# A change to a kernel

A Trainium2 kernel in raw Bass. Each change is traced through the code before it is run; then its result is given, and at the end why.

## The inputs

From the reference program:

~~~python
kernel_name = 'mk_adaln_d1_jaxref_r8_ed8d82'
~~~

The reference program's inputs, by name, type and shape:

~~~text
L0_attn_x: float32 [1, 1024, 256]
L0_attn_Wq: float32 [256, 256]
L0_attn_bq: float32 [256]
L0_attn_Wk: float32 [256, 256]
L0_attn_bk: float32 [256]
L0_attn_Wv: float32 [256, 256]
L0_attn_bv: float32 [256]
L0_attn_Wo: float32 [256, 256]
L0_attn_bo: float32 [256]
L0_attn_slopes: float32 [16]
L0_ffn_router_w: float32 [16, 256]
L0_ffn_expert_bias: float32 [16]
L0_ffn_gate_proj: float32 [16, 256, 224]
L0_ffn_up_proj: float32 [16, 256, 224]
L0_ffn_down_proj: float32 [16, 224, 256]
L0_c: float32 [1, 256]
L0_wmod: float32 [256, 1536]
~~~

## The kernel

This version passes the check below. Parts that the changes do not touch are left out, as marked.

~~~python
from contextlib import ExitStack
import numpy as np
import concourse.bass as bass
from concourse import mybir
F32 = mybir.dt.float32
BF16 = mybir.dt.bfloat16
U32 = mybir.dt.uint32
I32 = mybir.dt.int32
ALU = mybir.AluOpType
ACT = mybir.ActivationFunctionType
AX_X = mybir.AxisListType.X
P = 128
T = 1024
NT = T // P
E = 256
KE = E // P
H = 16
D = E // H
# ... lines 19 to 44 left out
NX = 16
TOPK = 4
INTER = 224
IH = INTER // 2
# ... lines 49 to 55 left out
HALF = P // 2
MAX_TILES = ((T * TOPK + NX * (HALF - 1)) // HALF + 1) // 2
NTAB = MAX_TILES
N_EXP = 2 * MAX_TILES
N_SIZES = T // HALF
LOOP_END = (MAX_TILES - 1) // 4
CODES = np.arange(NT * TOPK)
def host_constants():
# ... lines 64 to 79 left out
    return {
        "ident": np.eye(P, dtype=np.float32),
# ... lines 82 to 89 left out
        "route": np.concatenate([pick] + [np.broadcast_to(r, (P, r.shape[-1])) for r in (
# ... lines 91 to 95 left out
def on_partitions(ap, n):
    return bass.AP(ap.tensor, ap.offset, [[0, n]] + [list(a) for a in ap.ap])
def adaln_block(nc, a, out):
    with ExitStack() as ctx:
# ... lines 100 to 110 left out
        xn_rows = dram("xn_rows", [T, E], F32)
        z_rows = dram("z_rows", [TOPK * T, E], F32)
        w_gu = sb("w_gu", [P, NX, KE, 2 * INTER])
        w_dn = sb("w_dn", [P, NX, 2, E])
        flat_gu = w_gu[:].rearrange("p x k n -> p (x k n)")
        flat_dn = w_dn[:].rearrange("p x k n -> p (x k n)")
# ... lines 117 to 130 left out
        wmod = early([P, KE, 6 * E])
        al_part = early([P, 6, T], BF16)
        xh = early([P, NT, E])
        early = carver(flat_dn)
        w_raw = early([P, 4, KE, E])
        wT = early([P, 4, KE, E])
        al_key = early([P, T])
        gsign = al_key[:, 0:2 * E].rearrange("p (g e) -> p g e", g=2)
        gabs = al_key[:, 2 * E:].rearrange("p (g e) -> p g e", g=2)
        qk_f = early([P, 2, CH])
        qk_r = early([P, 2, CH])
        rw_raw = early([NX, E])
        x_sb = sb("x_sb", [P, NT, E])
        hT = sb("hT", [P, KE, T])
        wo_sb = sb("wo_sb", [P, KE, E])
# ... lines 146 to 148 left out
        modc = sb("modc", [P, 4, KE])
        gates = sb("gates", [P, 2, E])
        qk_bias = sb("qk_bias", [P, 2, KE])
        q_bias_s = sb("q_bias_s", [P, KE])
        v_bias = sb("v_bias", [P, E])
        o_bias = sb("o_bias", [P, E])
# ... lines 155 to 158 left out
        ident = sb("ident", [P, P])
# ... lines 160 to 172 left out
        v_all = sb("v_all", [P, NT, E])
# ... lines 174 to 207 left out
        before = late([P, NT, NX])
# ... lines 209 to 225 left out
        xg = late([P, 4, E])
        xT = late([P, 2, KE, P])
        silu = late([P, 2, INTER])
        hid = late([P, 2, INTER])
        hidT = late([P, 2, 2, P])
        y_sb = late([P, 4, E])
# ... lines 232 to 239 left out
        w_gu2 = k_st[:].rearrange("p c s n -> p (c s n)").bitcast(F32)[:, 0:2 * KE * 2 * INTER].rearrange("p (s n) -> p s n", s=2)
        w_dn2 = q_st[:].rearrange("p s n -> p (s n)").bitcast(F32).rearrange("p (s n) -> p s n", s=2)
# ... lines 242 to 246 left out
        ps = ctx.enter_context(nc.psum_tensor("ps", [P, 8, CH], F32))
# ... lines 248 to 355 left out
        gu_staged = sem("gu_staged")
        dn_staged = sem("dn_staged")
        tab_parts = sem("tab_parts")
        tab_done = sem("tab_done")
        gathered = [sem(f"gathered{s}") for s in range(4)]
        xgT_ready = sem("xgT_ready")
        xT_act = sem("xT_act")
        xT_dve = sem("xT_dve")
        gu_ready = sem("gu_ready")
        silu2_done = sem("silu2_done")
        hid_done = sem("hid_done")
        hidT_ready = sem("hidT_ready")
        hidT_evac = sem("hidT_evac")
        y_ready = sem("y_ready")
        y_evac = sem("y_evac")
        scattered = [sem(f"scattered{s}") for s in range(4)]
# ... lines 372 to 382 left out
            return sum(e == engine for e in emptied_by[:group + 1])
        def wait_emptied(eng, group):
            s = dve_evac if emptied_by[group] == "dve" else act_evac
            eng.wait_ge(s, count(group, emptied_by[group]))
        def settle(eng):
            eng.sem_inc(settled, 1)
        def at(i, c, k=1):
            return k * (4 * i + c)
        def steps(step):
            for c in range(-2, H):
                step(c)
        def maxima(c, p):
            g, q = (c + 1, 6) if p == 0 else (c + 2, 2 * p - 2)
# ... lines 396 to 404 stand in the diff
                                 qk_part[D * first - P * f:D * last - P * f, w, f, part, :])
        def load_rows(eng, t):
            eng.dma_start(z_sb[t], z_rows.rearrange("(p t j) e -> p t j e", t=NT, j=TOPK)[:, t]).then_inc(z_in[t], 16)
        @block.sync
        def _(sp):
            wm = a["wmod"].rearrange("(k p) m -> p k m", p=P)
            for k in range(2):
                sp.dma_start(x_sb[:, 4 * k:4 * k + 4, :],
                             a["x"].rearrange("(t p) e -> p t e", p=P)[:, 4 * k:4 * k + 4, :]).then_inc(x_in[k], 16)
            sp.dma_start(ident[:], a["ident"]).then_inc(ident_in, 16)
            def load_w(n):
                w = a[("Wq", "Wk", "Wv", "Wo")[n]]
                sp.dma_start(w_raw[:, n], w.rearrange("(k p) e -> p k e", p=P)).then_inc(w_in[n], 16)
# ... lines 418 to 420 left out
            sp.dma_start(wmod[:, :, 2 * E:], wm[:, :, 2 * E:]).then_inc(wmod_in[1], 16)
# ... lines 422 to 425 left out
            sp.dma_start(q_st[R_QK:R_QK + R_AL], a["query_rows"].bitcast(BF16).unsqueeze(1).broadcast_to([R_AL, SLOTS, T])).then_inc(rows_in, 16)
            sp.dma_start(k_st[R_QK + R_AL:R_ALL].rearrange("p c s n -> p (c s) n"),
                         a["one_rows"].bitcast(BF16).unsqueeze(1).broadcast_to([R_M, NCH * SLOTS, T])).then_inc(rows_in, 16)
            def store_head(h, w):
                rows, p0 = (q_rows, k_rows)[w], D * h
                for k in range(2):
                    src = (qk_part[p0:p0 + D, 0, 0, 0:2, :] if w == 0 else
                           qk_part[p0:p0 + D, 1, 0, k:k + 1, :].broadcast_to([D, 2, T]))
                    sp.dma_start(rows[h, 2 * D * k:2 * D * k + 2 * D, :].rearrange("(g r) t -> r g t", g=2),
                                 src).then_inc(qk_head[h], 16)
            def store_terms(n, first, last, terms):
                for w in range(2):
                    for g in terms:
                        store_term(sp, w, 0, first, last, g).then_inc(qk_stored[n], 16)
# ... lines 440 to 514 left out
            for s in range(4):
                sp.wait_ge(scattered[s], 16 * len(range(s, MAX_TILES, 4)))
# ... lines 517 to 523 left out
        def _(act):
# ... lines 525 to 530 left out
            act.dma_start(wmod[:, :, 0:2 * E], wm[:, :, 0:2 * E]).then_inc(wmod_in[0], 16)
# ... lines 532 to 536 left out
            act.activation(cond_silu[:], cond[:], ACT.Silu).then_inc(silu_done, 1)
            act.wait_ge(mod_done, 1)
            for ch in range(NCH):
                g = XT + KE * ch
                act.wait_ge(pe_group, g + 1)
                act.activation(hT[:, 0, CH * ch:CH * ch + CH], ps[:, bank_of[g], :], ACT.Identity,
                               bias=modc[:, 0, 0:1], scale=modc[:, 1, 0:1]).then_inc(act_evac, 1)
            def evac_qk(n, g, w, f, ch):
# ... lines 545 to 547 left out
                bias = q_bias_s[:, f:f + 1] if w == 0 else qk_bias[:, 1, f:f + 1]
                act.activation(qk_f[:, n % 2], ps[:, bank_of[g], :], ACT.Identity, bias=bias,
                               scale=D ** -0.5 if w == 0 else 1.0).then_inc(act_evac, 1)
                act.wait_ge(act_evac, count(g, "act"))
                act.copy(qk_part[:, w, f, 0, CH * ch:CH * ch + CH], qk_f[:, n % 2]).then_inc(qk_first, 1)
            def second_part(n, w, f, ch):
                act.wait_ge(qk_rest, n + 1)
                act.copy(qk_part[:, w, f, 1, CH * ch:CH * ch + CH], qk_r[:, n % 2]).then_inc(qk_second, 1)
            def make_bias_t(h):
# ... lines 557 to 559 left out
                for third in range(3):
                    act.activation(bias_t[:, h % 2, w * third:w * third + w], dist[:, w * third:w * third + w], ACT.Identity,
                                   scale=slopes[:, h:h + 1]).then_inc(bias_a_done, 1)
# ... lines 563 to 566 left out
            for w in range(2, 4):
                act.wait_ge(pe_group, WV + w - 1)
                act.copy(wT[:, w].rearrange("p k f -> p (k f)"), ps[:, bank_of[WV + w - 2], :]).then_inc(act_evac, 1)
# ... lines 570 to 573 left out
            act.copy(modc[:, 2:4, :].rearrange("p m k -> p (m k)"), ps[:, bank_of[MODB], 0:2 * KE]).then_inc(raw_mod, 1)
            act.copy(rwT[:], ps[:, bank_of[MODB], 32:32 + KE * NX].rearrange("p (k x) -> p k x", k=KE).unsqueeze(2).broadcast_to([P, KE, 2, NX])).then_inc(act_evac, 1)
            act.wait_ge(pe_group, GATE + 1)
            act.copy(gates[:].rearrange("p g e -> p (g e)"), ps[:, bank_of[GATE], :]).then_inc(act_evac, 1)
            for g in range(4):
                act.wait_ge(pe_group, V0 + g + 1)
                act.copy(v_all[:, 2 * g:2 * g + 2, :].rearrange("p t e -> p (t e)"), ps[:, bank_of[V0 + g], :]).then_inc(act_evac, 1)
# ... lines 581 to 589 left out
            def part_rows(g):
# ... lines 591 to 593 left out
                act.copy(m_f[:], ps_m).then_inc(m_copied, 1)
# ... lines 595 to 615 left out
            def evac_o(h):
# ... lines 617 to 619 left out
                act.copy(o_sb[:, h % 2, :], ps_o).then_inc(o_evac, 1)
# ... lines 621 to 627 left out
            act.copy(attT[P - 2 * D:P, 1, 0:CH], ps_turn[0]).then_inc(att_act, 1)
            root(0)
            act.wait_ge(rstd2_done, 1)
            for t in range(TC):
                act.activation(xn[:, t, :], x_sb[:, t, :], ACT.Identity, bias=shift2[:, t:t + 1],
                               scale=rstd[:, t:t + 1]).then_inc(xn_done[0], 1)
            root(1)
            for g in range(4):
                hf, k = g // KE, g % KE
                act.wait_ge(xnT_ready, g + 1)
                act.activation(hT[:, k, CH * hf:CH * hf + CH], ps[:, 4 + g, :], ACT.Identity,
                               bias=modc[:, 2, k:k + 1], scale=modc[:, 3, k:k + 1]).then_inc(xnT_evac, 1)
            act.wait_ge(lt_ready, 2)
            act.copy(scores_x[:, 1, :], ps[:, 1, 0:P]).then_inc(lt_evac[1], 1)
            call_table(ACT.Exp)
            act.wait_ge(top_shift, 1)
            act.activation(top_e, top_w, ACT.Exp).then_inc(top_exp, 1)
            act.wait_ge(w_top_done, 1)
            for n, t in enumerate(SUM_PE):
# ... lines 647 to 677 stand in the diff
                load_rows(act, t)
        @block.gpsimd
        def _(pool):
            pool.dma_start(al_sign[:], a["alibi_sign"]).then_inc(sign_in, 16)
            pool.dma_start(slope_hc[:], bass.AP(a["slopes"].tensor, a["slopes"].offset, [[1, H], [0, NT], [1, 1]])).then_inc(sign_in, 16)
            pool.dma_start(slopes[:], on_partitions(a["slopes"], P)).then_inc(slopes_in, 16)
            for n, b in enumerate(("bq", "bk")):
                pool.dma_start(qk_bias[:, n, :], a[b].rearrange("(k p) -> p k", p=P), allow_slow_non_contiguous=True).then_inc(consts_in, 16)
            pool.dma_start(v_bias[:], on_partitions(a["bv"], P)).then_inc(consts_in, 16)
            pool.dma_start(o_bias[:], on_partitions(a["bo"], P)).then_inc(consts_in, 16)
            pool.dma_start(x_bias[:], on_partitions(a["expert_bias"], P)).then_inc(late_in, 16)
            pool.dma_start(triangle[:].rearrange("p a b -> p (a b)"), a["triangle"].bitcast(BF16)).then_inc(late_in, 16)
            pool.dma_start(route[:], a["route"]).then_inc(late_in, 16)
# ... lines 691 to 693 left out
            def make_bias_p(h):
                pool.wait_ge(max_used, NT * h - NT)
                pool.tensor_scalar(bias_t[:, h % 2, :], dist[:], slopes[:, h:h + 1], None, ALU.mult).then_inc(bias_p_done, 1)
            def make_bias_d(h):
                if h >= D_SLOTS:
                    pool.wait_ge(exp_done, NU * (h - D_SLOTS + 1))
                pool.tensor_scalar(bias_d[:, h % D_SLOTS, :], dist[:, DIST0:DIST0 + P], slopes[:, h:h + 1], None,
                                   ALU.mult).then_inc(bias_d_done, 1)
# ... lines 702 to 712 left out
            link(pool.tensor_scalar(al_key[:], al_key[:], slope_hc[:, 0:1], None, ALU.mult))
# ... lines 714 to 733 left out
            for g in range(4):
                pool.wait_ge(act_evac, count(V0 + g, "act"))
                last = pool.tensor_tensor(v_all[:, 2 * g:2 * g + 2, :], v_all[:, 2 * g:2 * g + 2, :],
                                          v_bias[:].unsqueeze(1).broadcast_to([P, 2, E]), ALU.add)
# ... lines 738 to 755 left out
            pool.tensor_scalar(modc[:, 3, :], modc[:, 3, :], 1.0, None, ALU.add).then_inc(raw_mod, 1)
            def gate_signs():
                pool.wait_ge(act_evac, count(GATE, "act"))
                link(pool.tensor_scalar(gsign[:], gates[:], 0.0, 2.0, ALU.is_ge, ALU.mult))
                link(pool.tensor_scalar(gsign[:], gsign[:], -1.0, None, ALU.add))
            def gate_sizes():
                link(pool.tensor_tensor(gabs[:], gates[:], gsign[:], ALU.mult))
                link(pool.tensor_scalar(gabs[:], gabs[:], GATE_MIN, None, ALU.max))
            def gate_output():
                link(pool.tensor_tensor(gates[:], gabs[:], gsign[:], ALU.mult))
                pool.wait_ge(act_evac, count(WO, "act"))
                pool.tensor_tensor(wo_sb[:], wT[:, 3], gates[:, 0:1, :].broadcast_to([P, KE, E]), ALU.mult).then_inc(wo_done, 1)
            def add_o_bias():
                link(pool.tensor_tensor(o_bias[:], o_bias[:], gates[:, 0, :], ALU.mult))
                pool.wait_ge(xh_done, NT)
                pool.tensor_tensor(x_sb[:], x_sb[:], o_bias[:].unsqueeze(1).broadcast_to([P, NT, E]), ALU.add).then_inc(xg_done, 1)
            def load_expert(n):
                for half, name in enumerate(("gate_proj", "up_proj")):
                    pool.dma_start(w_gu[:, n:n + 1, :, INTER * half:INTER * half + INTER],
                                   a[name][n:n + 1].rearrange("x (k p) n -> p x k n", p=P)).then_inc(w_done, 16)
                pool.dma_start(w_dn[0:IH, n:n + 1, :, :],
                               a["down_proj"][n:n + 1].rearrange("x (k p) n -> p x k n", p=IH)).then_inc(w_done, 16)
            parts = ((0, P // D), (P // D, H_LOOP))
            def join_sums(k):
                first, last = parts[k]
                for s in range(2):
                    pool.wait_ge(o_stored[s], 16 * last // 2)
                pool.dma_start(sum_c[NT * first:NT * last, :],
                               os_rows[first:last, D, :].rearrange("h (a n) -> h a n", n=P)).then_inc(sums_in, 16)
            def join_heads(k, a, b):
                pool.dma_start(attT[D * a:D * b, k, :], os_rows[parts[k][0] + a:parts[k][0] + b, 0:D, :]).then_inc(att_in, 16)
            def store_inverses(k):
                first, last = parts[k]
                pool.wait_ge(sums_done, k)
                pool.dma_start(inv_rows[first:last].rearrange("h (a n) -> (h a) n", n=P),
                               sum_c[NT * first:NT * last, :]).then_inc(inv_stored, 16)
            def load_inverses(k, a, b):
                pool.wait_ge(inv_stored, 16 * k)
                first = parts[k][0]
                pool.dma_start(inv[D * a:D * b, k, :],
                               inv_rows[first + a:first + b].unsqueeze(1).broadcast_to([b - a, D, T])).then_inc(att_in, 16)
# ... lines 797 to 838 left out
                    load_expert(n)
            def first_expert(c):
                return sum(n < c for n in LOAD_STEPS)
            steps(step)
            pool.wait_ge(att_in, 16 * 4)
            for n in range(len(LOAD_STEPS), NX):
                load_expert(n)
            pool.wait_ge(tab_done, 1)
            pool.wait_ge(xn_stored, 32)
            def gather(n):
                if n >= 4:
                    pool.wait_ge(xgT_ready, n - 3)
                pool.indirect_dma_start(xg[:, n % 4, :], None, xn_rows,
# ... lines 852 to 870 stand in the diff
            dve.memset(table_call[:, 0:1], 1.0).then_inc(preload, 1)
            dve.memset(junk[:], 0.0).then_inc(preload, 1)
            def link(ins):
                chain[0] += 1
                ins.then_inc(dve_chain, 1)
                dve.wait_ge(dve_chain, chain[0])
            for t in range(NT):
                if t % 4 == 0:
                    dve.wait_ge(x_in[t // 4], 16)
                last = dve.bn_stats(stats[:, t, :], x_sb[:, t, :])
            link(last)
            for t in range(NT):
                last = dve.bn_aggr(mv[:, t, :], stats[:, t, :])
            link(last)
            dve.tensor_scalar(std[:], mv[:, :, 1], LN_EPS, None, ALU.add).then_inc(var_done, 1)
            dve.wait_ge(std_done, 1)
            link(dve.reciprocal(rstd[:], std[:]))
            for t in range(NT):
                dve.tensor_scalar(xh[:, t, :], x_sb[:, t, :], mv[:, t, 0:1], rstd[:, t:t + 1],
                                  ALU.subtract, ALU.mult).then_inc(xh_done, 1)
# ... lines 891 to 894 left out
            link(dve.tensor_scalar(al_sign[:], al_sign[:], slope_hc[:, 0:1], None, ALU.mult))
# ... lines 896 to 899 left out
            dve.tensor_copy(al_part[:, 3:6, :].rearrange("p g (j n) -> p g j n", n=P),
                            sign_part[:].unsqueeze(3).broadcast_to([P, 3, NT, P])).then_inc(sign_done, 1)
            dve.wait_ge(pe_group, MODA + 1)
            dve.tensor_copy(modc[:, 0:2, :].rearrange("p m k -> p (m k)"), ps[:, bank_of[MODA], 0:2 * KE]).then_inc(dve_evac, 1)
            dve.wait_ge(dve_evac, MODA + 1)
            dve.tensor_scalar(modc[:, 1, :], modc[:, 1, :], 1.0, None, ALU.add).then_inc(mod_done, 1)
            dve.wait_ge(mod_done, 1)
            for ch in range(NCH):
                g = XT + KE * ch + 1
                dve.wait_ge(pe_group, g + 1)
                dve.tensor_scalar(hT[:, 1, CH * ch:CH * ch + CH], ps[:, bank_of[g], :], modc[:, 1, 1:2], modc[:, 0, 1:2],
                                  ALU.mult, ALU.add).then_inc(dve_evac, 1)
            dve.tensor_copy(cond_bc[:], cond_silu[:].unsqueeze(2).broadcast_to([P, KE, P])).then_inc(bc_done, 1)
            dve.wait_ge(consts_in, 16 * 4)
            dve.tensor_scalar(q_bias_s[:], qk_bias[:, 0, :], D ** -0.5, None, ALU.mult).then_inc(q_bias_done, 1)
# ... lines 915 to 923 left out
            def step(c):
                for p in range(NT // 2):
                    both = maxima(c, p)
                    if both:
                        row_max(*both)
                    if c >= 0:
                        own_tile(c, 2 * p)
                    if both:
                        row_max(both[0], both[1] + 1)
# ... lines 933 to 940 left out
            def row_max(g, q):
# ... lines 942 to 949 left out
                dve.tensor_tensor_reduce(
                    junk[:, n % 2, :], ps_max[n % 2].rearrange("p b n -> p (b n)"), bias_t[:, g % 2, off:off + T], 1.0, -3.0e38,
                    ALU.add, ALU.max, mx[:, g % 2, q:q + 1]).then_inc(max_used, 1)
            def own_tile(c, j):
# ... lines 954 to 958 left out
                dve.tensor_tensor(bank[:, t * P:t * P + P], bank[:, t * P:t * P + P], bias_d[:, c % D_SLOTS, :],
                                  ALU.add).then_inc(own_done, 1)
# ... lines 961 to 963 left out
            def spread_inverses():
# ... lines 965 to 967 left out
                dve.tensor_tensor(inv[r, 0, :].rearrange("p (a n) -> p a n", a=NT), sum_c[r, :].unsqueeze(1).broadcast_to([P // 2, NT, P]),
                                  row_part.unsqueeze(2).broadcast_to([P // 2, NT, P]), ALU.mult).then_inc(spread_done, 1)
            def normalise_first():
                dve.wait_ge(att_in, 16 * 2)
                dve.wait_ge(inv_ready, 1)
                dve.tensor_tensor(attT[:, 0, :], attT[:, 0, :], ps[:, 2:4, :].rearrange("p b n -> p (b n)"),
                                  ALU.mult).then_inc(att_done, 1)
            def normalise_last(h):
# ... lines 976 to 978 left out
                dve.tensor_tensor(attn_l[:, :, :, n:n + D], ps_ot[:, :, :, 0:D],
                                  rsum[:].unsqueeze(3).broadcast_to([P, 2, G, D]), ALU.mult).then_inc(att_last, 1)
            def normalise(rows, k):
                dve.tensor_tensor(attT[rows, k, :], attT[rows, k, :], inv[rows, k, :], ALU.mult).then_inc(att_done, 1)
# ... lines 983 to 989 left out
            def residual(t):
                dve.wait_ge(y1_ready, t + 1)
                dve.tensor_tensor(x_sb[:, t, :], ps[:, y1_banks[t % 4], 0:E], x_sb[:, t, :], ALU.add).then_inc(x2_done, 1)
                dve.wait_ge(x2_done, t + 1)
                dve.bn_stats(stats[:, t, :], x_sb[:, t, :]).then_inc(stats_done, 1)
            def variance(hf):
# ... lines 996 to 999 left out
                dve.tensor_scalar(std[:, TC * hf:TC * hf + TC], mv[:, TC * hf:TC * hf + TC, 1], LN_EPS, None,
                                  ALU.add).then_inc(var2_done, 1)
# ... lines 1002 to 1008 left out
            dve.scalar_tensor_tensor(out=shift2, in0=mv[:, 0:TC, 0], scalar=-1.0, in1=rstd[:, 0:TC],
                                     op0=ALU.mult, op1=ALU.mult).then_inc(rstd2_done, 1)
# ... lines 1011 to 1015 left out
            for t in range(TC, NT):
                dve.tensor_scalar(xn[:, t, :], x_sb[:, t, :], mv[:, t, 0:1], rstd[:, t:t + 1],
                                  ALU.subtract, ALU.mult).then_inc(xn_done[1], 1)
# ... lines 1019 to 1026 left out
            for hf in range(NCH):
                dve.wait_ge(logits_ready, hf + 1)
                link(dve.tensor_tensor(logits[:, TC * hf:TC * hf + TC, :],
                                       ps[:, hf, P:2 * P].rearrange("p (t x) -> p t x", t=TC)[:, :, 0:NX],
                                       x_bias[:].unsqueeze(1).broadcast_to([P, TC, NX]), ALU.add))
# ... lines 1032 to 1039 left out
                link(dve.tensor_tensor(hot[:, r], top_i[:, r].unsqueeze(3).broadcast_to([P, TC, TOPK, NX]),
                                       c_experts.unsqueeze(1).unsqueeze(1).broadcast_to([P, TC, TOPK, NX]), ALU.is_equal))
                link(dve.tensor_tensor(pairs[:, r], hot[:, r, 0:2], hot[:, r, 2:4], ALU.add))
                dve.tensor_tensor(mask[:, r], pairs[:, r, 0], pairs[:, r, 1], ALU.add).then_inc(mask_done, 1)
            dve.tensor_tensor(top_w, top8[:, :, 0:TOPK], top8[:, :, 0:1].broadcast_to([P, NT, TOPK]),
                              ALU.subtract).then_inc(top_shift, 1)
            dve.wait_ge(top_exp, 1)
            link(dve.tensor_reduce(top_s, top_e, AX_X, ALU.add))
            link(dve.reciprocal(top_s, top_s))
            dve.tensor_tensor(top_w, top_e, top_s.unsqueeze(2).broadcast_to([P, NT, TOPK]), ALU.mult).then_inc(w_top_done, 1)
            dve.wait_ge(before_ready, 1)
            counts = ps[:, 3, 0:NX]
            link(dve.tensor_tensor(over, counts.unsqueeze(2).broadcast_to([P, NX, N_SIZES]),
                                   c_sizes.unsqueeze(1).broadcast_to([P, NX, N_SIZES]), ALU.is_gt))
            link(dve.tensor_reduce(n_tiles, over, AX_X, ALU.add))
            dve.memset(starts, 1.0)
            link(dve.tensor_copy(before, ps[:, 2, 0:P].rearrange("p (t x) -> p t x", t=NT)))
            link(dve.tensor_tensor_scan(ends, starts, n_tiles, 0.0, ALU.mult, ALU.add))
            link(dve.tensor_tensor(starts, ends, n_tiles, ALU.subtract))
            link(dve.tensor_scalar(starts, starts, float(HALF), None, ALU.mult))
            link(dve.tensor_tensor(before, before, starts.unsqueeze(1).broadcast_to([P, NT, NX]), ALU.add))
            link(dve.tensor_tensor(hot_a, hot, before.unsqueeze(2).broadcast_to([P, NT, TOPK, NX]), ALU.mult))
            link(dve.tensor_reduce(pos, hot_a, AX_X, ALU.add))
# ... lines 1063 to 1069 left out
            def low(n):
                r = slice(part * n, part * n + part)
                dve.tensor_tensor(hot_lo[:, :, r], lo_b.rearrange("p t j -> p (t j)")[:, r].unsqueeze(1).broadcast_to([P, P, part]),
                                  lo_rep.rearrange("p (s n) -> p s n", n=tab_n)[:, :, r], ALU.is_equal).then_inc(hot_done, 1)
            rep = hi_rep.rearrange("p (s n) -> p s n", n=tab_n)
            dve.tensor_tensor(hot_hi[:, 0], hi_b.rearrange("p t j -> p (t j)").unsqueeze(1).broadcast_to([P, NTAB, tab_n]),
# ... lines 1076 to 1078 left out
            dve.tensor_tensor(hot_hi[:, 1], hot_hi[:, 0], rep[:, NTAB:NTAB + 1].broadcast_to([P, NTAB, tab_n]),
                              ALU.mult).then_inc(hot_done, 1)
            low(1)
            dve.wait_ge(hot_done, 3)
            dve.tensor_scalar(hot_hi[:, 0], hot_hi[:, 0], c_token, None, ALU.mult).then_inc(hot_done, 1)
# ... lines 1084 to 1086 left out
            link(dve.tensor_reduce(exp_f, ended, AX_X, ALU.add))
            dve.tensor_scalar(exp_f, exp_f, float(NX - 1), None, ALU.min).then_inc(exp_col, 1)
            dve.wait_ge(table_ready, 1)
            dve.tensor_copy(tab_f, ps[:, 4, NTAB:2 * NTAB])
            dve.tensor_scalar(tab_e, ps[:, 4, 0:NTAB], 0.0, 2.0 * TOPK * T, ALU.is_equal, ALU.mult).then_inc(tab_parts, 1)
            dve.wait_ge(tab_parts, 1)
            link(dve.scalar_tensor_tensor(out=tab_f, in0=ps[:, 4, 0:NTAB], scalar=float(NT * TOPK), in1=tab_f,
                                          op0=ALU.mult, op1=ALU.add))
            link(dve.scalar_tensor_tensor(out=tab_i[:, :, 1], in0=tab_f, scalar=-float(NT * TOPK), in1=tab_e, op0=ALU.add, op1=ALU.add))
            dve.tensor_scalar(tab_i[:, :, 0], tab_i[:, :, 1], TOPK.bit_length() - 1, T - 1, ALU.logical_shift_right,
                              ALU.bitwise_and).then_inc(tab_done, 1)
            dve.wait_ge(exp_row, 1)
            dve.tensor_copy(exp_i, ps[0:1, 5, 0:N_EXP]).then_inc(exp_known, 1)
            def stage_gate_up(i, c):
                e = dve.value_load(exp_i[0:1, bass.ds(at(i, c, 2) + 1, 1)], min_val=0, max_val=NX - 1)
# ... lines 1102 to 1133 stand in the diff
                    for j in range(TOPK):
                        ins = dve.scalar_tensor_tensor(out=x_sb[:, t, :], in0=z_sb[t][:, j, :], scalar=top_w[:, t, j:j + 1],
                                                       in1=x_sb[:, t, :], op0=ALU.mult, op1=ALU.add)
                        if j < TOPK - 1:
                            link(ins)
                else:
                    n = SUM_PE.index(t)
                    dve.wait_ge(sum_ready, n + 1)
                    ins = dve.tensor_tensor(x_sb[:, t, :], ps[:, n % 4, 0:E], x_sb[:, t, :], ALU.add)
                ins.then_inc(acc_done, 1)
        @block.tensor
        def _(pe):
            def group(g):
# ... lines 1147 to 1150 left out
            def transpose_w(w, g):
                pe.wait_ge(w_in[w], 16)
                b = group(g)
                for k in range(KE):
                    for f in range(KE):
                        last = pe.transpose(b[:, k * E + f * P:k * E + f * P + P],
                                            w_raw[:, w, f, k * P:k * P + P], ident[:])
                last.then_inc(pe_group, 1)
            def modulations(b, first, n):
                for m in range(KE * n):
                    for k in range(KE):
                        o = (KE * first + m) * P
# ... lines 1163 to 1171 left out
            def later_group(n):
                if n == 0:
# ... lines 1174 to 1177 left out
                    for k in range(KE):
                        last = pe.transpose(b[:, 32 + k * NX:32 + k * NX + NX], rw_raw[:, k * P:k * P + P], ident[0:NX, 0:NX])
                    last.then_inc(pe_group, 1)
                elif n == 1:
                    pe.wait_ge(bc_done, 1)
                    b = group(GATE)
                    for n, m in enumerate((2, 5)):
                        for k in range(KE):
                            last = pe.matmul(b[:, n * E:n * E + E], cond_bc[:, k, :], wmod[:, k, m * E:m * E + E],
                                             start=(k == 0), stop=(k == KE - 1))
                    last.then_inc(pe_group, 1)
                else:
                    pe.wait_ge(act_evac, count(WV, "act"))
                    b = group(V0 + n - 2)
                    for half in range(2):
                        t = 2 * (n - 2) + half
                        for k in range(KE):
                            last = pe.matmul(b[:, half * E:half * E + E], hT[:, k, t * P:t * P + P], wT[:, 2, k, :],
# ... lines 1196 to 1208 left out
            for n in range(4):
# ... lines 1210 to 1212 left out
                for t in range(TC):
                    last = pe.transpose(b[:, t * P:t * P + P], xh[:, TC * ch + t, k * P:k * P + P], ident[:])
# ... lines 1215 to 1231 left out
            def step(c):
# ... lines 1233 to 1236 left out
                for p in range(NT // 2):
                    both = maxima(c, p)
                    if both:
                        scores(*both)
                        scores(both[0], both[1] + 1)
# ... lines 1242 to 1272 left out
            def scores_t(c, j, ch):
# ... lines 1274 to 1287 left out
                if own:
                    t = j % TC
                    for g in range(G):
                        last = pe.matmul(ps_st[n % 3][32 * g:32 * g + 32, t * P:t * P + P], ident[:, 32 * g:32 * g + 32],
                                         bias_d[:, c % D_SLOTS, :], start=False, stop=True)
                last.then_inc(st_ready, 1)
            def sum_pv(c, pair):
                if pair == 0:
# ... lines 1296 to 1299 left out
                pe.wait_ge(exp_done, NU * c + 4 * pair + 4)
                for j in (2 * pair, 2 * pair + 1):
# ... lines 1302 to 1305 left out
            def rows_t(g):
# ... lines 1307 to 1311 left out
                pe.transpose(ps_m, mx[:, g % 2, :], ident[:]).then_inc(mT_ready, 1)
# ... lines 1313 to 1325 left out
            def project_o(t, k):
                return pe.matmul(ps[:, y1_banks[t % 4], 0:E], attT[:, k, t * P:t * P + P], wo_sb[:, k, :],
# ... lines 1328 to 1336 left out
            for t in range(NT):
                g, b = t // 2, t % 2
                last = pe.transpose(ps_turn[t // TC][:, t % TC * P:t % TC * P + P], attn_l[:, b, g, :], ident[:])
# ... lines 1340 to 1352 left out
            def turn_xn(hf, k):
                for t in range(TC):
                    last = pe.transpose(ps[:, 4 + KE * hf + k, t * P:t * P + P], xn[:, TC * hf + t, k * P:k * P + P], ident[:])
# ... lines 1356 to 1364 left out
            def turn_route(hf):
                pe.wait_ge(lt_evac[hf], 1)
                pe.transpose(ps[:, hf, P:2 * P], scores_x[:, hf, :], ident[:]).then_inc(logits_ready, 1)
# ... lines 1368 to 1387 left out
            for n in range(tab_n):
                if n % (tab_n // 4) == 0:
                    pe.wait_ge(hot_done, (5, 5, 6, 7)[n // (tab_n // 4)])
                last = pe.matmul(ps[:, 4, 0:2 * NTAB], hot_lo[:, :, n], hot_hi[:, :, :, n], start=(n == 0),
                                 stop=(n == tab_n - 1))
            last.then_inc(table_ready, 1)
            pe.wait_ge(exp_col, 1)
            pe.transpose(ps[0:1, 5, 0:N_EXP], exp_f, ident[0:N_EXP, 0:N_EXP]).then_inc(exp_row, 1)
            keep_warm(WARM_GATHER, 6)
            pe.wait_ge(tab_done, 1)
            pe.wait_ge(exp_known, 1)
            pe.wait_ge(w_done, 16 * 3 * NX)
            def expert(i, c):
# ... lines 1401 to 1454 stand in the diff
                pe.wait_ge(z_in[t], 16)
                if n >= 4:
                    pe.wait_ge(acc_done, SUM_PE[n - 4] + 1)
                for j in range(TOPK):
                    last = pe.matmul(ps[:, n % 4, 0:E], diags[TOPK * n + j], z_sb[t][:, j, :], start=(j == 0),
                                     stop=(j == TOPK - 1))
                last.then_inc(sum_ready, 1)
_INPUTS = {"x": "L0_attn_x", "Wq": "L0_attn_Wq", "Wk": "L0_attn_Wk", "Wv": "L0_attn_Wv", "Wo": "L0_attn_Wo",
           "bq": "L0_attn_bq", "bk": "L0_attn_bk", "bv": "L0_attn_bv", "bo": "L0_attn_bo",
           "slopes": "L0_attn_slopes", "router_w": "L0_ffn_router_w", "expert_bias": "L0_ffn_expert_bias",
           "gate_proj": "L0_ffn_gate_proj", "up_proj": "L0_ffn_up_proj", "down_proj": "L0_ffn_down_proj",
           "c": "L0_c", "wmod": "L0_wmod"}
def kernel(**inputs):
# ... lines 1468 to 1471 left out
    arrays["x"] = arrays["x"].reshape(T, E)
# ... lines 1473 to 1475 left out
    out = nc.dram_tensor("out_0", (T, E), F32, kind="ExternalOutput").ap()
    adaln_block(nc, aps, out)
    r = run_bass_kernel_spmd(nc, [{f"in_{n}": v for n, v in arrays.items()}], core_ids=[0])
    return r.results[0]["out_0"].reshape(1, T, E)
~~~

## The check

Each version is built for the chip and then run in the instruction-level simulator with its race detector on. The run must end, and the outputs must be finite and agree with the reference within bounds. A version can fail by a data race, a semaphore race, a deadlock, NaN or inf, wrong values, a read of memory that it has not written, or a refusal by the build. The simulator fills memory that was never written with NaN and refuses most reads of bytes that still belong to an earlier tile. The race detector takes semaphore waits and drains, with what follows from them, as order. Queue order serves between TensorE's matmuls and transposes, except in the row-tile case below; on another engine it does not order a compute instruction's write after an earlier compute instruction's read, whatever the distance. It also counts as data races, when nothing orders them, two engines on one PSUM bank and 32-partition quadrant, reads included; two matmuls from different row tiles of one tiling mode into one bank and quadrant; and two Pool instructions in which different Q7 cores both read or both write the same 16 partitions, the cores being counted from each operand's start partition. A wait on an engine's compute instruction covers its earlier compute instructions. Most reads of SBUF or PSUM bytes last written under another tensor's name are refused, padding included.

## Change 1, to the kernel above

~~~diff
--- before.py
+++ after.py
@@ -396,9 +396,19 @@
             return (g, q) if 0 <= g < H else None
         def own_unit(j):
             return NCH * j + j // TC
-        def tiles(eng, tile, first, last):
-            for k in range(first, last):
-                tile(0, k)
+        def number(i, c):
+            return 4 * i + c if isinstance(i, int) else None
+        def halved(i, c):
+            return 2 * i + c // 2
+        ROW_BANKS = ((0, 1), (5, 7))
+        def by_pairs(eng, pair, last):
+            for k in range(0, 8, 2):
+                pair(0, k)
+            with eng.Fori(2, LOOP_END) as i:
+                for c in range(0, 4, 2):
+                    pair(i, c)
+            for k in range(4 * LOOP_END, last, 2):
+                pair(LOOP_END, k - 4 * LOOP_END)
         def store_term(eng, w, f, first, last, g):
             rows, part = ((q_rows, Q_PARTS[g]), (k_rows, K_PARTS[g]))[w]
             return eng.dma_start(rows[first:last, D * g:D * g + D, :],
@@ -647,31 +657,45 @@
                 for j in range(TOPK):
                     act.activation(diags[TOPK * n + j], ident[:], ACT.Identity, scale=top_w[:, t, j:j + 1]).then_inc(diag_done, 1)
             call_table(ACT.Silu)
-            def tile(i, c):
-                k = 4 * i + c if isinstance(i, int) else None
-                if k is None or k + 1 < MAX_TILES:
-                    act.wait_ge(xgT_ready, at(i, c + 1) + 1)
-                    if k is None or k + 1 >= 2:
-                        act.wait_ge(gu_ready, at(i, c + 1) - 1)
-                    act.activation(xT[:, (c + 1) % 2, 0, :], ps[:, 0, 0:P], ACT.Identity,
-                                   bias=modc[:, 2, 0:1], scale=modc[:, 3, 0:1]).then_inc(xT_act, 1)
-                if k is None or 0 <= k - 1 < MAX_TILES:
-                    act.wait_ge(hidT_ready, at(i, c - 1) + 1)
-                    if k is None or k - 1 >= 2:
-                        act.wait_ge(y_ready, at(i, c - 1) - 1)
-                    act.copy(hidT[0:IH, (c - 1) % 2], ps[0:IH, 4 + (c - 1) % 2, 0:2 * P].rearrange("p (a n) -> p a n", a=2)).then_inc(hidT_evac, 1)
+            def norm_rows(i, c):
+                k = number(i, c)
+                act.wait_ge(xgT_ready, at(i, c) + 1)
+                if k is None or k >= 2:
+                    act.wait_ge(gu_ready, at(i, c) - 1)
+                act.activation(xT[:, c % 2, 0, :], ps[:, ROW_BANKS[c % 2][0], 0:P], ACT.Identity,
+                               bias=modc[:, 2, 0:1], scale=modc[:, 3, 0:1]).then_inc(xT_act, 1)
+            def copy_hidden(i, c):
+                k = number(i, c)
+                act.wait_ge(hidT_ready, at(i, c) + 2)
+                if k is None or k >= 2:
+                    act.wait_ge(y_ready, at(i, c))
+                act.copy(hidT[0:IH], ps[0:IH, 4, 0:4 * P].rearrange("p (s a n) -> p s a n", s=2, a=2)).then_inc(hidT_evac, 1)
+            def apply_silu(i, c):
+                k = number(i, c)
+                act.wait_ge(gu_ready, at(i, c) + 1)
+                if k is None or k >= 2:
+                    act.wait_ge(hid_done, at(i, c) - 1)
+                act.activation(silu[:, c % 2, :], ps[:, 2 + c % 2, 0:INTER], ACT.Silu).then_inc(silu2_done, 1)
+            def pair(i, c):
+                k = number(i, c)
+                if k is None or k < MAX_TILES:
+                    norm_rows(i, c)
+                    norm_rows(i, c + 1)
+                if k is None or k >= 2:
+                    copy_hidden(i, c - 2)
+                    stage_down(i, c - 2)
+                if k is None or k < MAX_TILES:
+                    apply_silu(i, c)
+                if k is None or k >= 2:
                     stage_down(i, c - 1)
-                if k is None or 0 <= k < MAX_TILES:
-                    act.wait_ge(gu_ready, at(i, c) + 1)
-                    if k is None or k >= 2:
-                        act.wait_ge(hid_done, at(i, c) - 1)
-                    act.activation(silu[:, c % 2, :], ps[:, 2 + c % 2, 0:INTER], ACT.Silu).then_inc(silu2_done, 1)
+                if k is None or k < MAX_TILES:
+                    apply_silu(i, c + 1)
             def stage_down(i, c):
                 e = act.value_load(exp_i[0:1, bass.ds(at(i, c, 2) + 1, 1)], min_val=0, max_val=NX - 1)
                 act.copy(w_dn2[0:IH, c % 2, :], w_dn[0:IH, bass.ds(e, 1)].rearrange("p x k n -> p (x k n)")).then_inc(dn_staged, 1)
             act.wait_ge(exp_known, 1)
             act.wait_ge(w_done, 16 * 3 * NX)
-            tiles(act, tile, -1, MAX_TILES + 1)
+            by_pairs(act, pair, MAX_TILES + 1)
             for s in range(4):
                 act.wait_ge(scattered[s], 16 * len(range(s, MAX_TILES, 4)))
             for t in range(1, NT, 2):
@@ -852,19 +876,19 @@
                                         bass.IndirectOffsetOnAxis(ap=tab_i[:, n, 0:1].bitcast(U32), axis=0),
                                         bounds_check=T - 1, oob_is_err=False).then_inc(gathered[n % 4], 16)
             def scatter(n):
-                pool.wait_ge(y_evac, n + 1)
+                pool.wait_ge(y_evac, n // 2 + 1 + (n == MAX_TILES - 1))
                 pool.indirect_dma_start(z_rows, bass.IndirectOffsetOnAxis(ap=tab_i[:, n, 1:2].bitcast(U32), axis=0),
                                         y_sb[:, n % 4, :], None, bounds_check=TOPK * T - 1,
                                         oob_is_err=False).then_inc(scattered[n % 4], 16)
             for n in range(4):
                 gather(n)
-            for n in range(MAX_TILES):
+            for n in range(0, MAX_TILES + 4, 2):
                 if n + 4 < MAX_TILES:
                     gather(n + 4)
-                if n >= 2:
-                    scatter(n - 2)
-            for n in range(MAX_TILES - 2, MAX_TILES):
-                scatter(n)
+                    gather(n + 5)
+                if n >= 4:
+                    scatter(n - 4)
+                    scatter(n - 3)
         @block.vector
         def _(dve):
             chain = [0]
@@ -1102,32 +1126,52 @@
                 if not isinstance(i, int) or c >= 2:
                     dve.wait_ge(gu_ready, at(i, c) - 1)
                 dve.tensor_copy(w_gu2[:, c % 2, :], w_gu[:, bass.ds(e, 1)].rearrange("p x k n -> p (x k n)")).then_inc(gu_staged, 1)
-            def tile(i, c):
-                k = 4 * i + c if isinstance(i, int) else None
-                if k is None or k + 1 < MAX_TILES:
-                    dve.wait_ge(xgT_ready, at(i, c + 1) + 1)
-                    if k is None or k + 1 >= 2:
-                        dve.wait_ge(gu_ready, at(i, c + 1) - 1)
-                    dve.tensor_scalar(xT[:, (c + 1) % 2, 1, :], ps[:, 1, 0:P], modc[:, 3, 1:2], modc[:, 2, 1:2],
-                                      ALU.mult, ALU.add).then_inc(xT_dve, 1)
-                if k is None or 1 <= k + 1 < MAX_TILES:
+            def norm_rows(i, c):
+                k = number(i, c)
+                dve.wait_ge(xgT_ready, at(i, c) + 1)
+                if k is None or k >= 2:
+                    dve.wait_ge(gu_ready, at(i, c) - 1)
+                dve.tensor_scalar(xT[:, c % 2, 1, :], ps[:, ROW_BANKS[c % 2][1], 0:P], modc[:, 3, 1:2], modc[:, 2, 1:2],
+                                  ALU.mult, ALU.add).then_inc(xT_dve, 1)
+            def hidden(i, c):
+                k = number(i, c)
+                dve.wait_ge(silu2_done, at(i, c) + 1)
+                if k is None or k >= 2:
+                    dve.wait_ge(hidT_ready, at(i, c) - 1)
+                dve.tensor_tensor(hid[:, c % 2, :], silu[:, c % 2, :], ps[:, 2 + c % 2, INTER:2 * INTER],
+                                  ALU.mult).then_inc(hid_done, 1)
+            def evacuate(i, c):
+                k = number(i, c)
+                s = c % 4
+                if k == MAX_TILES - 2:
+                    for n, y in enumerate((ps[:, 6, 0:E], ps[:, 7, 0:E])):
+                        dve.wait_ge(y_ready, k + n + 1)
+                        dve.wait_ge(scattered[s + n], k // 4 * 16)
+                        dve.tensor_tensor(y_sb[:, s + n, :], y, gates[:, 1, :], ALU.mult).then_inc(y_evac, 1)
+                    return
+                dve.wait_ge(y_ready, at(i, c) + 2)
+                if k is None or k >= 4:
+                    dve.wait_ge(scattered[s], (i + c // 4) * 16)
+                    dve.wait_ge(scattered[s + 1], (i + c // 4) * 16)
+                dve.tensor_tensor(y_sb[:, s:s + 2, :], ps[:, 6, 0:2 * E].rearrange("p (s n) -> p s n", s=2),
+                                  gates[:, 1, :].unsqueeze(1).broadcast_to([P, 2, E]), ALU.mult).then_inc(y_evac, 1)
+            def pair(i, c):
+                k = number(i, c)
+                if k is None or k < MAX_TILES:
+                    norm_rows(i, c)
+                    norm_rows(i, c + 1)
                     stage_gate_up(i, c + 1)
-                if k is None or 0 <= k < MAX_TILES:
-                    dve.wait_ge(silu2_done, at(i, c) + 1)
-                    if k is None or k >= 2:
-                        dve.wait_ge(hidT_ready, at(i, c) - 1)
-                    dve.tensor_tensor(hid[:, c % 2, :], silu[:, c % 2, :], ps[:, 2 + c % 2, INTER:2 * INTER],
-                                      ALU.mult).then_inc(hid_done, 1)
-                if k is None or 0 <= k - 2 < MAX_TILES:
-                    s = (c - 2) % 4
-                    dve.wait_ge(y_ready, at(i, c - 2) + 1)
-                    if k is None or k - 2 >= 4:
-                        dve.wait_ge(scattered[s], (i + (c - 2) // 4) * 16)
-                    dve.tensor_tensor(y_sb[:, s, :], ps[:, 6 + c % 2, 0:E], gates[:, 1, :], ALU.mult).then_inc(y_evac, 1)
+                if k is None or k >= 4:
+                    evacuate(i, c - 4)
+                if k is None or k < MAX_TILES:
+                    hidden(i, c)
+                    if k is None or k + 2 < MAX_TILES:
+                        stage_gate_up(i, c + 2)
+                    hidden(i, c + 1)
             dve.wait_ge(exp_known, 1)
             dve.wait_ge(w_done, 16 * 3 * NX)
             stage_gate_up(0, 0)
-            tiles(dve, tile, -1, MAX_TILES + 2)
+            by_pairs(dve, pair, MAX_TILES + 3)
             for t in range(NT):
                 if t in SUM_DVE:
                     dve.wait_ge(z_in[t], 16)
@@ -1401,54 +1445,74 @@
                 return pe.value_load(exp_i[0:1, bass.ds(at(i, c, 2), 1)], min_val=0, max_val=NX - 1)
             def both(n):
                 return [(h, slice(HALF * h, min(HALF * h + HALF, n))) for h in range(2)]
-            def tile(i, c):
-                k = 4 * i + c if isinstance(i, int) else None
-                if k is None or 0 <= k < MAX_TILES:
-                    e = expert(i, c)
-                if k is None or k + 1 < MAX_TILES:
-                    s = (c + 1) % 4
-                    pe.wait_ge(gathered[s], (i + (c + 1) // 4) * 16 + 16)
-                    if k is None or k + 1 >= 1:
-                        pe.wait_ge(xT_act, at(i, c + 1))
-                        pe.wait_ge(xT_dve, at(i, c + 1))
-                    for kk in range(KE):
-                        last = pe.transpose(ps[:, kk, 0:P], xg[:, s, kk * P:kk * P + P], ident[:])
-                    last.then_inc(xgT_ready, 1)
-                if k is None or 0 <= k - 1 < MAX_TILES:
-                    pe.wait_ge(hid_done, at(i, c - 1) + 1)
-                    if k is None or k - 1 >= 2:
-                        pe.wait_ge(hidT_evac, at(i, c - 1) - 1)
-                    for kk in range(2):
-                        last = pe.transpose(ps[0:IH, 4 + (c - 1) % 2, kk * P:kk * P + P],
-                                            hid[:, (c - 1) % 2, kk * IH:kk * IH + IH], ident[:])
-                    last.then_inc(hidT_ready, 1)
-                if k is None or 0 <= k < MAX_TILES:
-                    pe.wait_ge(xT_act, at(i, c) + 1)
-                    pe.wait_ge(xT_dve, at(i, c) + 1)
-                    if k is None or k >= 2:
-                        pe.wait_ge(hid_done, at(i, c) - 1)
-                    pe.wait_ge(gu_staged, at(i, c) + 1)
-                    for kk in range(KE):
-                        for h, r in both(P):
-                            last = pe.matmul(ps[r, 2 + c % 2, 0:2 * INTER], xT[:, c % 2, kk, r],
-                                             w_gu2[:, c % 2, 2 * INTER * kk:2 * INTER * kk + 2 * INTER] if h else
-                                             w_gu[:, bass.ds(e, 1), kk, :].rearrange("p x n -> p (x n)"),
-                                             start=(kk == 0), stop=(kk == KE - 1))
-                    last.then_inc(gu_ready, 1)
-                if k is None or 0 <= k - 2 < MAX_TILES:
-                    e2 = expert(i, c - 2)
-                    pe.wait_ge(hidT_evac, at(i, c - 2) + 1)
-                    if k is None or k - 2 >= 2:
-                        pe.wait_ge(y_evac, at(i, c - 2) - 1)
-                    pe.wait_ge(dn_staged, at(i, c - 2) + 1)
-                    for kk in range(2):
-                        for h, r in both(P):
-                            last = pe.matmul(ps[r, 6 + c % 2, 0:E], hidT[0:IH, c % 2, kk, r],
-                                             w_dn2[0:IH, c % 2, E * kk:E * kk + E] if h else
-                                             w_dn[0:IH, bass.ds(e2, 1), kk, :].rearrange("p x n -> p (x n)"),
-                                             start=(kk == 0), stop=(kk == 1))
-                    last.then_inc(y_ready, 1)
-            tiles(pe, tile, -1, MAX_TILES + 2)
+            def turn_rows(i, c):
+                k = number(i, c)
+                s = c % 4
+                pe.wait_ge(gathered[s], (i + c // 4) * 16 + 16)
+                if k is None or k >= 2:
+                    pe.wait_ge(xT_act, at(i, c) - 1)
+                    pe.wait_ge(xT_dve, at(i, c) - 1)
+                for kk in range(KE):
+                    last = pe.transpose(ps[:, ROW_BANKS[c % 2][kk], 0:P], xg[:, s, kk * P:kk * P + P], ident[:])
+                last.then_inc(xgT_ready, 1)
+            def turn_hidden(i, c):
+                k = number(i, c)
+                pe.wait_ge(hid_done, at(i, c) + 1)
+                if k is None or k >= 2:
+                    pe.wait_ge(hidT_evac, halved(i, c))
+                for kk in range(2):
+                    o = (2 * (c % 2) + kk) * P
+                    last = pe.transpose(ps[0:IH, 4, o:o + P],
+                                        hid[:, c % 2, kk * IH:kk * IH + IH], ident[:])
+                last.then_inc(hidT_ready, 1)
+            def gate_up(i, c):
+                k = number(i, c)
+                e = expert(i, c)
+                pe.wait_ge(xT_act, at(i, c) + 1)
+                pe.wait_ge(xT_dve, at(i, c) + 1)
+                if k is None or k >= 2:
+                    pe.wait_ge(hid_done, at(i, c) - 1)
+                pe.wait_ge(gu_staged, at(i, c) + 1)
+                for kk in range(KE):
+                    for h, r in both(P):
+                        last = pe.matmul(ps[r, 2 + c % 2, 0:2 * INTER], xT[:, c % 2, kk, r],
+                                         w_gu2[:, c % 2, 2 * INTER * kk:2 * INTER * kk + 2 * INTER] if h else
+                                         w_gu[:, bass.ds(e, 1), kk, :].rearrange("p x n -> p (x n)"),
+                                         start=(kk == 0), stop=(kk == KE - 1))
+                last.then_inc(gu_ready, 1)
+            def down(i, c):
+                k = number(i, c)
+                e = expert(i, c)
+                pe.wait_ge(hidT_evac, halved(i, c) + 1)
+                if k is None or k >= 2:
+                    pe.wait_ge(y_evac, halved(i, c))
+                y = ps[:, 7, 0:E] if k == MAX_TILES - 1 else ps[:, 6, E * (c % 2):E * (c % 2) + E]
+                pe.wait_ge(dn_staged, at(i, c) + 1)
+                for kk in range(2):
+                    for h, r in both(P):
+                        last = pe.matmul(y[r], hidT[0:IH, c % 2, kk, r],
+                                         w_dn2[0:IH, c % 2, E * kk:E * kk + E] if h else
+                                         w_dn[0:IH, bass.ds(e, 1), kk, :].rearrange("p x n -> p (x n)"),
+                                         start=(kk == 0), stop=(kk == 1))
+                last.then_inc(y_ready, 1)
+            def pair(i, c):
+                k = number(i, c)
+                if k == 0:
+                    for n in range(2):
+                        turn_rows(i, n)
+                        gate_up(i, n)
+                    return
+                if k is None or k < MAX_TILES:
+                    turn_rows(i, c)
+                    turn_rows(i, c + 1)
+                turn_hidden(i, c - 2)
+                turn_hidden(i, c - 1)
+                if k is None or k < MAX_TILES:
+                    gate_up(i, c)
+                    gate_up(i, c + 1)
+                down(i, c - 2)
+                down(i, c - 1)
+            by_pairs(pe, pair, MAX_TILES + 1)
             keep_warm(WARM_TAIL, 4)
             pe.wait_ge(diag_done, TOPK * len(SUM_PE))
             for n, t in enumerate(SUM_PE):
~~~

### Trace

1. Hunks in order.
- Helpers: `tiles` (unrolled) becomes `by_pairs`; new `number`, `halved`, `ROW_BANKS = ((0, 1), (5, 7))`; a register loop `eng.Fori(2, LOOP_END)`.
- ACT: split into `norm_rows` (banks 0/5), `copy_hidden` (bank 4, one copy per two tiles, `hidT_evac`), `apply_silu` (banks 2/3), `stage_down` (`w_dn2`).
- Pool: `scatter` counts `y_evac` by pairs; gathers and scatters go two at a time.
- DVE: `norm_rows` (banks 1/7), `hidden`, `evacuate` (bank 6 for two tiles; 6 and 7 for the last two), `stage_gate_up` reordered.
- PE: `turn_rows`, `turn_hidden`, `gate_up`, `down`, `pair`.

2. Loop bounds. (4096 + 1008)//64 = 79, (79+1)//2 = 40, so MAX_TILES = 40 and LOOP_END = 9. Static pairs are k = 0, 2, 4, 6 with i = 0; the loop i = 2..8 with c = 0, 2 gives k = 8..34; the tail starts at 36 with i = 9. ACT and PE (`last` 41) take 36, 38, 40; DVE (`last` 43) takes 36, 38, 40, 42. Every tile is covered once provided `Fori` excludes its end, as the tail's start implies. That helper's definition is not printed. `at(i, c)`, `halved` and `(i + c // 4) * 16` are linear in i, and `c - 4`, `c - 2` floor correctly: c = -2 gives i-1 and slot 2.

3. Row banks. `turn_rows(k)` waits `xT_act` and `xT_dve` ≥ k-1, so tile k-2, the last user of that bank pair, has been read. ACT reads only 0 or 5 and DVE only 1 or 7, so no bank is read by both. Are banks 5 and 7 free at tile 1, where no such wait exists? Bank 5 held the `exp_i` row, and PE waited `exp_known`. Before `turn_rows(0, 1)`, PE issued `gate_up(0, 0)`, which waits `xT_act` ≥ 1 and `xT_dve` ≥ 1; these cover all earlier ACT and DVE work, including reads of bank 7. Closed by the interleaving under `if k == 0`.

4. xT. Writers wait `gu_ready` ≥ k-1, so the matmuls of tile k-2 are done; `gate_up` waits k+1 on both writers. At k = 2 this is ≥ 1 and at 39 it is ≥ 38. Closed.

5. Gate/up. `gate_up(k)` writes bank 2 + c%2 after `hid_done` ≥ k-1. `hidden(k-2)` itself waited for the silu, so both readers are past. `w_gu2`: stages run in the order 0, 1, 2, ..., 39: pair k stages k+1, then k+2 if below 40. In the loop, k = 34 stages 36 (i = 8, c = 4), and pair 36 then stages 37 and 38. Each stage waits `gu_ready` ≥ tile-1, which frees the slot. `gate_up(3)` needs `gu_staged` ≥ 4, met by the first stage of DVE pair 2.

6. Hidden transposes. Both tiles share bank 4, at columns 0..255 and 256..511: 2 KiB, one full bank. Could PE's odd-tile transpose meet ACT's read? ACT waits `hidT_ready` ≥ at + 2, both tiles. PE's next write waits `hidT_evac` ≥ halved: tile 2 or 3 needs 1, tile 38 or 39 needs 19. Twenty copies are made in all and `down(39)` needs 20. The copy's shapes are [112, 2, 2, 128] on both sides, 512 elements from PSUM to SBUF, legal on ScalarE. `hidT` is rewritten after `y_ready` ≥ k', which covers both readers of the preceding pair. `hid` is rewritten after `hidT_ready` ≥ k-1. Closed.

7. w_dn2. `stage_down` has no wait of its own. Tile k' needs `y_ready` ≥ k'-1 and tile k'+1 needs k'. `copy_hidden` stands before both and waits `y_ready` ≥ k'. At tile 2 this is 2, given by PE pair 2. Closed.

8. y in bank 6. Tiles 2m and 2m+1 use columns 0..255 and 256..511 of one bank. Does the odd tile's `start` spoil the even one? The Trainium skill, "PSUM — Partial Sum Buffer", states that `first_mm` clears bits over the whole bank for the quadrants written, but not data. The even tile's two kk steps are finished when `down(i, c - 1)` begins, so nothing accumulates on the cleared bits. The two halves h lie in different quadrants (partitions 0-63 and 64-127), so they do not clear each other within a tile. They are column tiles, with K from partition 0, not different row tiles.

9. Bank 6 against DVE. `evacuate` waits `y_ready` ≥ at + 2, both written; PE's next pair waits `y_evac` ≥ m. For tiles 38 and 39: 38 goes to bank 6, 39 to bank 7 by `k == MAX_TILES - 1`, known statically as i = 9. DVE reads bank 6 at `y_ready` ≥ 39 while PE writes bank 7: different banks. Bank 7's last reader, DVE's `norm_rows` of tile 39, was waited for in `gate_up(39)`. `k == MAX_TILES - 2` is false for None, and the loop never reaches 38.

10. Operands of the merged evacuation: one PSUM input [P, 2, 256], SBUF gates broadcast to the same shape, SBUF out `y_sb[:, s:s + 2, :]` with s = 0 or 2. Only one PSUM tensor input, which the skill page just cited permits.

11. Scatter counts. `y_evac` is 19 for pairs 0..18 and ends at 21. Tile 0 or 1 waits 1, 36 or 37 waits 19, 38 waits 20, 39 waits 21. The evacuation of tiles 4 and 5 runs in the loop (i = 2, c = -4): scattered[0] and [1] ≥ 16, correct. Tile 32 waits 128; tiles 38 and 39 wait 38//4*16 = 144, nine scatters of slots 2 and 3. A slot's next scatter follows a wait for its previous full count, so no two DMAs share a semaphore in flight, the hazard named by the Trainium skill's "DMA: Bandwidth & Descriptors".

12. Gathers. Pool n = 0, 2, ..., 34 issues n+4 and n+5, ending with 38 and 39; each waits `xgT_ready` ≥ n-3 for its own tile number, and PE had waited that slot's `gathered`. Scatters run at n = 4..42, giving 0..39.

13. Deadlock. PE pair k: turns need gathers k and k+1, issued at Pool n = k-4, before that trip's scatters. `turn_hidden` needs DVE pair k-2. `gate_up(k+1)` needs the stage in DVE pair k, before `evacuate(k-4)`. `down(k-2)` needs that evacuation, whose own waits need only PE pair k-2 and the scatters of k-8 and k-7. Those stand at Pool n = k-4 behind gathers k and k+1, which need turns k-4 and k-3. `stage_down(k-1)` follows `apply_silu(k)`, which needs `gate_up(k)`, before PE's `down`. `apply_silu(k+1)` needs `hid_done` ≥ k, from the previous pair. No cycle. At pair 40, ACT needs `y_ready` ≥ 38, given in PE pair 38; DVE pair 42 needs 39 and 40 from PE pair 40.

14. Tail. `keep_warm(WARM_TAIL, 4)` names bank 4, last read by ACT's final copy, which `down(38)` waited for; its body is left out. The sums use banks 0-3 after `z_in`, which follows all scatters and so all evacuations.

15. Weighing. No fault was found. The riskiest new access is the write of banks 5 and 7 at tile 1, closed by `gate_up` of tile 0 with its `xT_act` and `xT_dve` waits; next is the shared bank 6, closed by `dve.wait_ge(y_ready, at(i, c) + 2)` and `pe.wait_ge(y_evac, halved(i, c))`. What stays open is the unprinted `Fori` with register-valued waits. The forecast is that it passes.

Verdict before the run: it passes the check (chance of passing: 85 in 100).

### Result

The version passed the check. It also gave the right result on a Trainium2 chip.

## Why change 1 passed

A near version failed with a data race:

~~~text
PsumBankConflict: PSUM bank conflict (core 0): Activation READ(ps) and the earlier DVE READ(ps) both use PSUM bank 0, partitions 0-31, and nothing orders them: the earlier instruction is DVE instruction #477 and engine Activation is only synchronized with DVE instructions through #475.
[cut]
~~~

From that version to this one (the hunks that bear on the fault; 7 others are left out):

~~~diff
--- before.py
+++ after.py
@@ -399,4 +399,7 @@
         def number(i, c):
             return 4 * i + c if isinstance(i, int) else None
+        def halved(i, c):
+            return 2 * i + c // 2
+        ROW_BANKS = ((0, 1), (5, 7))
         def by_pairs(eng, pair, last):
             for k in range(0, 8, 2):
@@ -660,12 +663,12 @@
                 if k is None or k >= 2:
                     act.wait_ge(gu_ready, at(i, c) - 1)
-                act.activation(xT[:, c % 2, 0, :], ps[:, c % 2, 0:P], ACT.Identity,
+                act.activation(xT[:, c % 2, 0, :], ps[:, ROW_BANKS[c % 2][0], 0:P], ACT.Identity,
                                bias=modc[:, 2, 0:1], scale=modc[:, 3, 0:1]).then_inc(xT_act, 1)
             def copy_hidden(i, c):
                 k = number(i, c)
-                act.wait_ge(hidT_ready, at(i, c) + 1)
+                act.wait_ge(hidT_ready, at(i, c) + 2)
                 if k is None or k >= 2:
-                    act.wait_ge(y_ready, at(i, c) - 1)
-                act.copy(hidT[0:IH, c % 2], ps[0:IH, 4 + c % 2, 0:2 * P].rearrange("p (a n) -> p a n", a=2)).then_inc(hidT_evac, 1)
+                    act.wait_ge(y_ready, at(i, c))
+                act.copy(hidT[0:IH], ps[0:IH, 4, 0:4 * P].rearrange("p (s a n) -> p s a n", s=2, a=2)).then_inc(hidT_evac, 1)
             def apply_silu(i, c):
                 k = number(i, c)
@@ -1130,5 +1132,5 @@
                 if k is None or k >= 2:
                     dve.wait_ge(gu_ready, at(i, c) - 1)
-                dve.tensor_scalar(xT[:, c % 2, 1, :], ps[:, c % 2, P:2 * P], modc[:, 3, 1:2], modc[:, 2, 1:2],
+                dve.tensor_scalar(xT[:, c % 2, 1, :], ps[:, ROW_BANKS[c % 2][1], 0:P], modc[:, 3, 1:2], modc[:, 2, 1:2],
                                   ALU.mult, ALU.add).then_inc(xT_dve, 1)
             def hidden(i, c):
@@ -1446,5 +1454,5 @@
                     pe.wait_ge(xT_dve, at(i, c) - 1)
                 for kk in range(KE):
-                    last = pe.transpose(ps[:, c % 2, kk * P:kk * P + P], xg[:, s, kk * P:kk * P + P], ident[:])
+                    last = pe.transpose(ps[:, ROW_BANKS[c % 2][kk], 0:P], xg[:, s, kk * P:kk * P + P], ident[:])
                 last.then_inc(xgT_ready, 1)
             def turn_hidden(i, c):
~~~

The easiest place to break is the pair of row evacuations. For each tile, ACT and DVE are released by the same `wait_ge(xgT_ready, at(i, c) + 1)`, and no wait orders one against the other. They must therefore read different PSUM banks. `ROW_BANKS = ((0, 1), (5, 7))` ensures this: ACT reads bank 0 or 5, DVE reads bank 1 or 7, and `turn_rows` writes both through `ROW_BANKS[c % 2][kk]`.

In the near version ACT read `ps[:, c % 2, 0:P]` and DVE read `ps[:, c % 2, P:2 * P]`: disjoint columns of one bank. The message reports this kind of clash: an Activation READ and an earlier DVE READ of `ps`, bank 0, partitions 0-31, with ACT synchronized with DVE only through #475 and the DVE read being #477. The pair is likely the two `norm_rows` of one even tile; the message gives no source line.

The deciding rule comes from the message and the stated check. The PSUM page agrees: two engines on one bank and quadrant collide, reads included and disjoint columns included, so the near version would likely do harm on a chip (not run). The kernel before change 1 was protected by `ps[:, 0, 0:P]` against `ps[:, 1, 0:P]`.

Banks 5 and 7 are free for this because the hidden transposes are packed into bank 4 and the outputs, tile 39's apart, into bank 6.

The trace in hindsight. The forecast was right. Step 3 decided it: "no bank is read by both" is the property that the near version lacked, although step 15 ranks the first write of banks 5 and 7 higher.

Step 5 is false in "Each stage waits `gu_ready` ≥ tile-1". The guard is `not isinstance(i, int) or c >= 2`, so tiles 0, 1 and 37 skip it; 37 is `stage_gate_up(9, 1)` in the tail. Tile 37 reuses the slot of tile 35 safely because `norm_rows(9, 1)` just before waits `gu_ready` ≥ 36.

Step 2's reading of `Fori` as excluding its end rested on an unprinted definition, and step 14's bank 4 for `keep_warm` on a left-out body. The pass is consistent with both and settles the doubt about register-valued waits in the loop.

To carry over. When PSUM banks are reassigned for double-buffering, check that two engines released by the same semaphore still read different banks (or quadrants): disjoint columns of one bank are not enough, even for two reads. Where a helper's own wait is guarded by a condition on `c`, test it in the tail, where `i` is an integer again.
